# A change to a kernel

A Trainium2 kernel in raw Bass. Each change is traced through the code before it is run; then its result is given, and at the end why.

## The inputs

From the reference program:

~~~python
kernel_name = 'mk_flamingo_gated_d2_seqx_r8_1cfba3'
~~~

The reference program's inputs, by name, type and shape:

~~~text
x: float32 [8, 128, 128]
ctx_1024: float32 [8, 77, 128]
mask_BxSxS2_bk1: bool [8, 128, 77]
g_xattn: float32 [2]
g_ffn: float32 [2]
L0_xattn_W_merge: float32 [128, 128]
L0_xattn_b_merge: float32 [128]
L0_ffn_dw_kernel: float32 [128, 1, 3]
L0_ffn_dw_bias: float32 [128]
L0_ffn_pw_w: float32 [128, 128]
L0_ffn_pw_b: float32 [128]
L0_ffn_router_w: float32 [8, 128]
L0_ffn_router_b: float32 [8]
L0_ffn_expert_w: float32 [8, 128, 128]
L0_ffn_expert_b: float32 [8, 128]
L0_ffn_out_w: float32 [128, 128]
L0_ffn_out_b: float32 [128]
L0_ffn_norm_w: float32 [128]
L0_ffn_ff_down_w: float32 [32, 128]
L0_ffn_ff_down_b: float32 [32]
L0_ffn_ff_up_w: float32 [128, 32]
L0_ffn_ff_up_b: float32 [128]
L1_xattn_W_q: float32 [128, 128]
L1_xattn_b_q: float32 [128]
L1_xattn_W_k: float32 [128, 128]
L1_xattn_b_k: float32 [128]
L1_xattn_W_v: float32 [128, 128]
L1_xattn_b_v: float32 [128]
L1_ffn_router_w: float32 [64, 128]
L1_ffn_correction_bias: float32 [64]
L1_ffn_up_w: float32 [64, 128, 64]
L1_ffn_down_w: float32 [64, 64, 128]
L1_ffn_shared_up_w: float32 [128, 256]
L1_ffn_shared_down_w: float32 [256, 128]
~~~

## The kernel

This version passes the check below. Parts that the changes do not touch are left out, as marked.

~~~python
from contextlib import ExitStack
import concourse.bass as bass
from concourse import mybir
F32 = mybir.dt.float32
F32R = mybir.dt.float32r
U8 = mybir.dt.uint8
ALU = mybir.AluOpType
ACT = mybir.ActivationFunctionType
AX_X = mybir.AxisListType.X
P = 128
NEG_INF = -1e9
PAD = -3.0e38
PICKED = 3.0e38
IS_PICKED = 1.0e38
def columns(**widths):
    at, out = 0, {}
    for name, width in widths.items():
        out[name] = slice(at, at + width)
        at += width
    return out, at
def layout(D, E0, E1, HID, KD):
    cols = columns(merge_T=D, wk=D, wv=D, bk=1, wq_T=D, bq=1, pw_T=D, dwk=KD, dwb=1, pwb=1, r0_T=E0, outw_T=D,
                   ffd_T=HID, r1_T=E1)
    rows = columns(gates=4, b_merge=D, r0b=E0, out_b=D, norm_w=D, ff_up_b=D, b_v=D, r1b=E1)
    return cols, rows
def flamingo_kernel(nc, x, ctx_tok, ctx_T, mask, w_cols, w_rows, expert_T, expert_b, ff_up, up_w, down_w, out):
    L, B, D = x.shape
    LK = ctx_tok.shape[0]
    E0 = expert_T.shape[1] // D
    HID = ff_up.shape[0]
    E1, HI, SH = 64, 64, 256
    KD = 3
    (C, _), (R, NR) = layout(D, E0, E1, HID, KD)
    T = 4
    HALVES = B // T
    N = T * P
    G8 = 8
    EG = E1 // G8
    TOPG = 4
    GW = 512
    EPG = GW // HI
    JB = GW // P
    GROUPS = 1 + E1 * HI // GW
    SHARED_J = SH // P
    U = HALVES * JB
    SCALE = float(D) ** -0.5
    assert L == P and D == P and LK <= P and N == 512 and 2 * E1 == P
    assert (GROUPS - 3) % 2 == 0
    with ExitStack() as ctx:
        def sb(name, shape, dt=F32):
            return ctx.enter_context(nc.sbuf_tensor(name, shape, dt))
        def halves(name, shape, dt=F32):
            return [sb(f"{name}{h}", shape, dt) for h in range(HALVES)]
        early_r = sb("early_r", [P, 8 * N], F32R)
        taken = {"early_r": 0}
        def carve(arena, shape):
            size = 1
            for n in shape[1:]:
                size *= n
            at = taken[arena.name]
            taken[arena.name] = at + size
            assert at + size <= arena.shape[1]
            ap = arena[0:shape[0], at:at + size]
            if len(shape) == 3:
                ap = ap.rearrange("p (a b) -> p a b", b=shape[2])
            return ap
# ... lines 67 to 70 left out
        W = sb("W", [P, w_cols.shape[1]])
        rows = sb("rows", [P, NR])
# ... lines 73 to 76 left out
        NB = E0 * P + N
# ... lines 78 to 96 left out
        featT = halves("featT", [P, N])
        KT = halves("KT", [P, T * LK])
        WK = halves("WK", [P, T * LK])
        bqK = halves("bqK", [1, T * LK])
        V = halves("V", [LK, T, P])
# ... lines 102 to 106 left out
        G = halves("G", [LK, T, P])
# ... lines 108 to 111 left out
        y_hi = [carve(early_r, [P, N]) for _ in range(HALVES)]
        y_lo = [carve(early_r, [P, N]) for _ in range(HALVES)]
        lv = halves("lv", [P, T, 16])
        top = halves("top", [P, T, 32])
        mr = halves("mr", [P, T, 16])
        mid = halves("mid", [P, T])
        rw = halves("rw", [P, T, E0])
# ... lines 119 to 148 left out
        banks = [ctx.enter_context(nc.psum_tensor(f"bank{n}", [P, 512], F32)) for n in range(8)]
        z_bank, c_bank, acc_bank, T_bank = banks[0:2], banks[2:4], banks[4:6], banks[6:8]
        def F(p, n):
            return banks[4 * p + n]
        def tiles(ap):
            return ap.rearrange("p (t n) -> p t n", t=T)
        per = {
# ... lines 156 to 169 left out
        sems = {name: ctx.enter_context(nc.semaphore(name)) for name in per}
        def sem(name):
            return ctx.enter_context(nc.semaphore(name))
# ... lines 173 to 176 left out
        grows_ready, exp_rounded, exp_split, dve_chain = sem("grows_ready"), sem("exp_rounded"), sem("exp_split"), sem("dve_chain")
        ew_pool, ew_dve = sem("ew_pool"), sem("ew_dve")
# ... lines 179 to 182 left out
        def dve_chunks(n):
            return (n + DVE_SHARE // 2) // DVE_SHARE
        def wait_weighted(eng, n):
            if dve_chunks(n + 1) > dve_chunks(n):
                eng.wait_ge(ew_dve, dve_chunks(n + 1))
            else:
                eng.wait_ge(ew_pool, n + 1 - dve_chunks(n + 1))
        def ez_bank(p, c):
            return F(p, (0, 1, 3)[c % 3])
        def weight_chunk(engine, p, c):
            t, half = divmod(c, 2)
            return engine.tensor_tensor(
                ew[:, t % 2, half * 512:(half + 1) * 512].rearrange("p (e o) -> p e o", o=P),
                es[:, (p * 2 * T + c) % 3, :].rearrange("p (e o) -> p e o", o=P),
                rw[p][:, t, half * 4:half * 4 + 4].unsqueeze(2).broadcast_to([P, 4, P]), ALU.mult)
        def wait(eng, name, p, k=None):
            eng.wait_ge(sems[name], p * per[name] + (per[name] if k is None else k))
        def signal(instruction, name):
            instruction.then_inc(sems[name], 1)
        STAGES = 22
        DVE_SHARE = 4
        def run_stages(front):
            for k in range(STAGES):
                for p in range(HALVES):
                    front(k, p)
        def run_groups(eng, group):
            group(1, 1)
            with eng.Fori(0, (GROUPS - 3) // 2) as i:
                group(i * 2 + 2, 0)
                group(i * 2 + 3, 1)
            group(GROUPS - 1, 0)
        SHARED_UNITS = HALVES * SHARED_J
        AHEAD = 4
        def base(q):
            if isinstance(q, int):
                return SHARED_UNITS + (q - 1) * U if q else 0
            return q * U + (SHARED_UNITS - U)
        def later(n, k):
            return not isinstance(n, int) or n >= k
        def group_columns(q):
            if isinstance(q, int):
                at = SH + (q - 1) * GW if q else 0
                return slice(at, at + (GW if q else SH))
            return bass.ds(q * GW + (SH - GW), GW)
# ... lines 227 to 243 left out
        def _(pool):
# ... lines 245 to 252 left out
            pool.wait_ge(ident_ready, 1)
            nc.gpsimd.tensor_tensor(pick[:], ident[:, 0:E1], ident[:, E1:], ALU.add).then_inc(ident_ready, 1)
            nc.gpsimd.memset(neg_inf[:], NEG_INF).then_inc(consts_ready, 1)
            nc.gpsimd.memset(ones2f[:], 1.0).then_inc(consts_ready, 1)
            def power(n, p):
                wait(pool, f"ln_var{n}", p)
                signal(nc.gpsimd.tensor_tensor(rstd[p][:], veps[p][:], neg_half[:], ALU.pow), f"ln_rstd{n}")
            def first_weights(q):
                pool.wait_ge(up_loaded, 16)
                pool.wait_ge(down_loaded, 16)
                w = group_columns(q)
                n = w.stop - w.start
                for hi, lo, src, ready in ((wu_hi, wu_lo, up_sb, wu_ready), (wd_hi, wd_lo, down_sb, wd_ready)):
                    nc.gpsimd.tensor_copy(hi[q][:, 0:n], src[:, w]).then_inc(ready, 1)
                    pool.wait_ge(ready, q * 2 + 1)
                    nc.gpsimd.tensor_tensor(lo[q][:, 0:n], src[:, w], hi[q][:, 0:n].bitcast(F32),
                                            ALU.subtract).then_inc(ready, 1)
            def add_row(dst, src, n, name):
                signal(nc.gpsimd.tensor_tensor(dst, src, grows[:, n:n + 1, :].broadcast_to([P, T, P]), ALU.add), name)
            def front(k, p):
                if k == 0:
# ... lines 274 to 279 left out
                    else:
                        pool.wait_ge(gates_ready, 1)
                        for n, (name, gate) in enumerate((("b_merge", 0), ("ff_up_b", 2), ("b_v", 1))):
                            nc.gpsimd.tensor_scalar(grows[:, n, :], rows[:, R[name]], tg[:, gate:gate + 1], None,
                                                    ALU.mult).then_inc(grows_ready, 1)
                        pool.wait_ge(exp_rounded, 2)
                        nc.gpsimd.tensor_tensor(exp_lo[:], expT[:], exp_hi[:].bitcast(F32), ALU.subtract).then_inc(exp_split, 1)
                elif k == 2:
                    if p == 0:
# ... lines 289 to 291 left out
                elif k == 3:
                    if p == 0:
                        nc.gpsimd.tensor_tensor(eb2[:], eb2[:].bitcast(F32), neg_row1[:].broadcast_to([2, NB]),
                                                ALU.mult).then_inc(exp_split, 1)
                        pool.wait_ge(exp_split, 2)
                        nc.gpsimd.tensor_tensor(eb2[:], eb2[:].bitcast(F32), eb[:], ALU.add).then_inc(exp_split, 1)
                elif k == 5:
                    power(1, p)
# ... lines 300 to 302 left out
                elif k == 12:
                    wait(pool, "h_ready", p)
                    signal(nc.gpsimd.tensor_scalar(cv[p][:], hp[p][:], tg[:, 2:3], None, ALU.mult), "gh_ready")
                    wait(pool, "gh_ready", p)
                    signal(nc.gpsimd.tensor_tensor(xb[p][:], xb[p][:], cv[p][:], ALU.add), "x1h_ready")
                elif k == 9:
                    wait(pool, "rw_ready", p)
                    for c in range(2 * T):
                        n = p * 2 * T + c
# ... lines 312 to 326 left out
                elif k == 18:
                    power(4, p)
                    if p == 1:
                        first_weights(1)
                        nc.gpsimd.tensor_copy(sel[1][:].rearrange("p (e i) -> p e i", i=HI),
                                              pick[:, 0:EPG].unsqueeze(2).broadcast_to([P, EPG, HI])).then_inc(sel_ready, 1)
            def unit(n, r):
                pool.wait_ge(hid_done, n + 1)
                pool.wait_ge(squared, n + 1)
                if later(n, 4):
                    pool.wait_ge(down_done, n - 3)
                nc.gpsimd.tensor_tensor(hid_lo[r % 4][:], hid[r % 2][:], hid_hi[r % 4][:].bitcast(F32),
                                        ALU.subtract).then_inc(lo_done, 1)
            def group(q, parity):
                for r in range(U):
                    unit(base(q) + r, r)
            run_stages(front)
            for r in range(SHARED_UNITS):
                unit(r, r)
            run_groups(pool, group)
        @block.scalar
        def _(act):
            act.dma_start(rows[:], w_rows.broadcast_to([P, NR])).then_inc(rows_loaded, 16)
            act.dma_start(ctxT[:], ctx_T).then_inc(attn_w_loaded, 16)
            act.dma_start(mask_in[:], mask).then_inc(attn_w_loaded, 16)
            act.dma_start(expT[:], expert_T).then_inc(expT_loaded, 16)
            act.dma_start(eb[:], expert_b.broadcast_to([2, NB])).then_inc(expT_loaded, 16)
            act.wait_ge(rows_loaded, 16)
            nc.scalar.activation(tg[:], rows[:, R["gates"]], ACT.Tanh).then_inc(gates_ready, 1)
            def table(n, function):
                nc.scalar.activation(unused[:, n:n + 1], tg[:, 0:1], function)
            def expert_silu(p, c):
                n = p * 2 * T + c
                wait(act, "ez_done", p, c + 1)
                if n >= 3:
                    wait_weighted(act, n - 3)
                signal(nc.scalar.activation(es[:, n % 3, :], ez_bank(p, c)[:], ACT.Silu), "ez_silu")
            def front(k, p):
                if k == 1:
                    wait(act, "q_T", p)
                    signal(nc.scalar.copy(featT[p][:], F(p, 0)[:]), "qT_copied")
                    if p == 0:
                        act.wait_ge(expT_loaded, 32)
                        nc.scalar.copy(exp_hi[:], expT[:]).then_inc(exp_rounded, 1)
                        nc.scalar.copy(eb2[:], eb[:]).then_inc(exp_rounded, 1)
                elif k == 4:
                    wait(act, "kv_done", p)
                    signal(nc.scalar.activation(KT[p][:], F(p, 2)[:, 0:T * LK], ACT.Identity, bias=W[:, C["bk"]]), "kv_copied")
                    signal(nc.scalar.copy(V[p][:], tiles(F(p, 3)[0:LK, :])), "kv_copied")
                    if p == 1:
                        table(4, ACT.Silu)
# ... lines 378 to 380 left out
                        last = nc.scalar.activation(att[p][:, t, :], att[p][:, t, :], ACT.Exp, bias=nmx[p][:, t:t + 1],
                                                    accum_out=total[p][:, t:t + 1])
                    signal(last, "att_exp")
                elif k == 6:
                    wait(act, "wk_done", p)
                    signal(nc.scalar.copy(WK[p][:], F(p, 0)[:, 0:T * LK]), "wk_copied")
                    signal(nc.scalar.copy(bqK[p][:], F(p, 3)[0:1, 0:T * LK]), "wk_copied")
                elif k == 3:
                    wait(act, "G_done", p)
                    signal(nc.scalar.copy(G[p][:], tiles(F(p, 0)[0:LK, :])), "G_copied")
                elif k == 5:
                    wait(act, "u_T", p)
                    signal(nc.scalar.copy(ucv[p][:, :, KD - 1:], tiles(F(p, 2)[:])), "uT_copied")
                elif k == 7:
                    wait(act, "pw_done", p)
                    signal(nc.scalar.activation(featT[p][:], F(p, 1)[:], ACT.Silu, bias=W[:, C["pwb"]]), "pw_silu")
                    wait(act, "y_ready", p)
                    signal(nc.scalar.copy(y_hi[p][:], featT[p][:]), "y_rounded")
                elif k == 8:
                    expert_silu(0, p)
                    wait(act, "lmid_ready", p)
                    signal(nc.scalar.activation(rw[p][:], rw[p][:], ACT.Tanh), "ltanh")
                elif k == 9:
                    for c in range(0 if p else 2, 2 * T):
                        expert_silu(p, c)
                elif k == 10:
                    wait(act, "comb_T", p)
                    signal(nc.scalar.copy(featT[p][:], F(p, 2)[:]), "comb_copied")
                elif k == 11:
                    wait(act, "hp_done", p)
                    for t in range(T):
                        last = nc.scalar.activation(cv[p][:, t, :], F(p, 0)[:, t * P:(t + 1) * P], ACT.Square, scale=float(D) ** -0.5,
                                                    accum_out=total[p][:, t:t + 1])
                    signal(last, "ssq_ready")
                    if p == 1:
                        table(0, ACT.Gelu)
                elif k == 12:
                    wait(act, "h_T", p)
                    signal(nc.scalar.copy(featT[p][:], F(p, 1)[:]), "hT_copied")
                elif k == 13:
                    wait(act, "ffd_done", p)
                    signal(nc.scalar.activation(gl[p][:], F(p, 2)[0:HID, :], ACT.Gelu, bias=ffu[:, P:P + 1]), "gelu_ready")
                    if p == 1:
                        table(1, ACT.Exp)
                elif k == 15:
                    wait(act, "q2_T", p)
                    signal(nc.scalar.copy(featT[p][:], F(p, 1)[:]), "q2T_copied")
                elif k == 16:
                    wait(act, "max2_ready", p)
# ... lines 430 to 433 left out
                elif k == 17:
                    wait(act, "P_T", p)
                    signal(nc.scalar.copy(G[p][:], tiles(F(p, 1)[0:LK, :])), "PT_copied")
                    if p == 1:
                        table(2, ACT.Sigmoid)
                elif k == 18:
                    wait(act, "xf_T", p)
                    signal(nc.scalar.copy(featT[p][:], F(p, 1)[:]), "xfT_copied")
                    signal(nc.scalar.copy(x_hi[p][:], F(p, 1)[:]), "xf_rounded")
                elif k == 19:
                    wait(act, "logits1", p)
                    signal(nc.scalar.activation(sg[p][:], tiles(F(p, 0)[:, 0:T * E1]), ACT.Sigmoid), "sigmoid")
                    if p == 1:
                        table(3, ACT.Sqrt)
                        for h in range(HALVES):
                            wait(act, "x3_T", h)
                            signal(nc.scalar.copy(featT[h][:], F(h, 2)[:]), "x3T_copied")
                elif k == 20:
                    wait(act, "c_ready", p)
# ... lines 453 to 457 left out
            def rounded(n, r):
                act.wait_ge(u_done, n + 1)
                if later(n, 4):
                    act.wait_ge(down_done, n - 3)
                nc.scalar.activation(hid_hi[r % 4][:], u[r % 4][:], ACT.Square).then_inc(squared, 1)
            def positive(n, r):
                act.wait_ge(z_done, n + 1)
                act.wait_ge(u_done, n - 3)
                nc.scalar.activation(relu[r % 4][:], z_bank[r % 2][:], ACT.Relu).then_inc(relu_done, 1)
# ... lines 467 to 484 left out
            def shared():
                for r in range(SHARED_UNITS):
                    act.wait_ge(z_done, r + 1)
                    nc.scalar.activation(u[r % 4][:], z_bank[r % 2][:], ACT.Relu).then_inc(u_done, 1)
                    act.wait_ge(u_done, r + 1)
                    if r >= 2:
                        act.wait_ge(lo_done, r - 1)
                    nc.scalar.activation(hid[r % 2][:], u[r % 4][:], ACT.Square).then_inc(hid_done, 1)
                    rounded(r, r)
# ... lines 494 to 506 left out
        def _(dve):
            V_ = nc.vector
            chain = [0]
            def mark(instruction):
                chain[0] += 1
                instruction.then_inc(dve_chain, 1)
            def own():
                dve.wait_ge(dve_chain, chain[0])
            def link(instruction):
                mark(instruction)
                own()
            def residual(n, p):
                if n == 0:
                    dve.wait_ge(x_loaded[p], 16)
                    return
                if n == 1:
                    wait(dve, "Y_done", p)
                    wait(dve, "xb_ready", p)
                    signal(V_.scalar_tensor_tensor(xr[p][:], tiles(F(p, 1)[:]), tg[:, 0:1], xb[p][:], ALU.mult, ALU.add), "x1_ready")
                elif n == 3:
                    wait(dve, "ffu_done", p)
                    wait(dve, "x1h_ready", p)
                    signal(V_.scalar_tensor_tensor(xr[p][:], tiles(F(p, 0)[:]), tg[:, 2:3], xb[p][:], ALU.mult, ALU.add), "x2_ready")
                elif n == 4:
                    wait(dve, "H_done", p)
                    wait(dve, "x2b_ready", p)
                    for t in range(T):
                        last = V_.scalar_tensor_tensor(xr[p][:, t, :], F(p, 2)[:, t * P:(t + 1) * P], rs[p][:, t:t + 1],
                                                       xb[p][:, t, :], ALU.mult, ALU.add)
                    signal(last, "x3_ready")
            READY = {1: "x1_ready", 3: "x2_ready", 4: "x3_ready"}
            def stream(n, p):
                return x_in[:, p * T:(p + 1) * T, :] if n == 0 else xr[p]
            def stats(n, p, tiles_):
                for t in tiles_:
                    mark(V_.bn_stats(bn[p][:, t, :], stream(n, p)[:, t, :]))
                return chain[0]
            def aggregate(p):
                for t in range(T):
                    mark(V_.bn_aggr(mv[p][:, t, :], bn[p][:, t, :]))
                return chain[0]
            def variances(n):
# ... lines 549 to 553 left out
                dve.wait_ge(dve_chain, counted)
                counted = aggregate(0)
                if n:
                    wait(dve, READY[n], 1)
                stats(n, 1, range(1))
                dve.wait_ge(dve_chain, counted)
                signal(V_.tensor_scalar(veps[0][:], mv[0][:, :, 1], 1e-5, None, ALU.add), f"ln_var{n}")
                dve.wait_ge(dve_chain, stats(n, 1, range(1, T)))
                dve.wait_ge(dve_chain, aggregate(1))
                signal(V_.tensor_scalar(veps[1][:], mv[1][:, :, 1], 1e-5, None, ALU.add), f"ln_var{n}")
            def normalise(p, src, n, name):
                wait(dve, f"ln_rstd{n}", p)
                for t in range(T):
                    last = V_.tensor_scalar(tok[p][:, t, :], src[:, t, :], mv[p][:, t, 0:1], rstd[p][:, t:t + 1],
                                            ALU.subtract, ALU.mult)
                signal(last, name)
            def row(name):
                return rows[:, R[name]].unsqueeze(1).broadcast_to([P, T, P])
            def front(k, p):
                x_p = x_in[:, p * T:(p + 1) * T, :]
                if k == 0:
                    if p == 0:
                        variances(0)
                    normalise(p, x_p, 0, "q_ready")
                elif k == 1:
                    if p == 1:
                        dve.wait_ge(ident_ready, 3)
                        dve.wait_ge(consts_ready, 2 + 5 * HALVES)
                        mark(V_.tensor_copy(ident_r[:], ident[:]))
                        mark(V_.tensor_copy(ones2[:], ones2f[:]))
                elif k == 2:
                    wait(dve, "scores", p)
                    link(V_.tensor_scalar(att[p][:], tiles(F(p, 1)[:, 0:T * LK]), SCALE, None, ALU.mult))
                    link(V_.copy_predicated(att[p][:], mask_in[:, p * T:(p + 1) * T, :], neg_inf[:]))
                    link(V_.tensor_reduce(mx[p][:], att[p][:], AX_X, ALU.max))
                    signal(V_.tensor_scalar(nmx[p][:], mx[p][:], -1.0, None, ALU.mult), "max_ready")
                elif k == 3:
                    wait(dve, "att_exp", p)
                    link(V_.reciprocal(rs[p][:], total[p][:]))
                    signal(V_.tensor_tensor(att[p][:], att[p][:], rs[p][:].unsqueeze(2).broadcast_to([P, T, LK]), ALU.mult), "att_ready")
                elif k == 4 and p == 1:
                    variances(1)
                elif k == 5:
                    normalise(p, xr[p], 1, "u_ready")
                elif k == 6:
                    wait(dve, "uT_copied", p)
                    dwk = C["dwk"].start
                    dve.wait_ge(ffn_w_loaded, 32)
                    link(V_.tensor_scalar(cv[p][:], ucv[p][:, :, KD - 1:], W[:, dwk + KD - 1:dwk + KD], W[:, C["dwb"]], ALU.mult, ALU.add))
                    link(V_.scalar_tensor_tensor(cv[p][:], ucv[p][:, :, 1:1 + P], W[:, dwk + 1:dwk + 2], cv[p][:], ALU.mult, ALU.add))
                    signal(V_.scalar_tensor_tensor(cv[p][:], ucv[p][:, :, 0:P], W[:, dwk:dwk + 1], cv[p][:], ALU.mult, ALU.add), "conv_ready")
                elif k == 7:
                    wait(dve, "pw_silu", p)
                    signal(V_.tensor_tensor(tiles(featT[p][:]), tiles(featT[p][:]), ucv[p][:, :, KD - 1:], ALU.add), "y_ready")
                    wait(dve, "y_rounded", p)
                    signal(V_.tensor_tensor(y_lo[p][:], featT[p][:], y_hi[p][:].bitcast(F32), ALU.subtract), "y_split")
                elif k == 8:
                    wait(dve, "logits0", p)
                    link(V_.tensor_tensor(lv[p][:, :, 0:E0], tiles(F(p, 2)[:, 0:T * E0]),
                                          rows[:, R["r0b"]].unsqueeze(1).broadcast_to([P, T, E0]), ALU.add))
                    for t in range(T):
                        mark(V_.max(top[p][:, t, 0:8], lv[p][:, t, 0:E0]))
                    own()
                    link(V_.tensor_tensor(mid[p][:], top[p][:, :, 0], top[p][:, :, 1], ALU.add))
                    signal(V_.scalar_tensor_tensor(rw[p][:], mid[p][:].unsqueeze(2).broadcast_to([P, T, E0]), -0.5,
                                                   lv[p][:, :, 0:E0], ALU.mult, ALU.add), "lmid_ready")
                    for t in range(T):
                        mark(V_.match_replace(mr[p][:, t, :], top[p][:, t, :].rearrange("p (a b) -> p a b", b=8)[:, :, 0:2],
                                              lv[p][:, t, :], PICKED))
                    own()
                    wait(dve, "ltanh", p)
                    link(V_.tensor_scalar(rw[p][:], rw[p][:], 0.5, 0.5, ALU.mult, ALU.add))
                    signal(V_.scalar_tensor_tensor(rw[p][:], mr[p][:, :, 0:E0], IS_PICKED, rw[p][:], ALU.is_ge, ALU.mult), "rw_ready")
                elif k == 9:
                    for t in range(T):
                        for c in (2 * t, 2 * t + 1):
                            n = p * 2 * T + c
                            if dve_chunks(n + 1) > dve_chunks(n):
                                wait(dve, "ez_silu", p, c + 1)
                                if n >= 4:
                                    dve.wait_ge(sems["tile_summed"], n // 2 - 1)
                                weight_chunk(V_, p, c).then_inc(ew_dve, 1)
                        for n in (p * 2 * T + 2 * t, p * 2 * T + 2 * t + 1):
                            wait_weighted(dve, n)
                        signal(V_.tensor_reduce(tok[p][:, t, :], ew[:, t % 2, :].rearrange("p (e o) -> p o e", o=P), AX_X, ALU.add),
                               "tile_summed")
                elif k == 11:
                    wait(dve, "ssq_ready", p)
                    signal(V_.tensor_scalar(veps[p][:], total[p][:], 1e-6, None, ALU.add), "ln_var2")
                elif k == 12:
                    wait(dve, "ln_rstd2", p)
                    for t in range(T):
                        last = V_.scalar_tensor_tensor(hp[p][:, t, :], F(p, 0)[:, t * P:(t + 1) * P], rstd[p][:, t:t + 1], rows[:, R["norm_w"]],
                                                       ALU.mult, ALU.mult)
                    signal(last, "h_ready")
                elif k == 13 and p == 1:
                    variances(3)
                elif k == 14:
                    normalise(p, xr[p], 3, "q2_ready")
                elif k == 16:
                    wait(dve, "scores2", p)
                    link(V_.tensor_reduce(mx[p][:], tiles(F(p, 0)[:, 0:T * LK]), AX_X, ALU.max))
                    signal(V_.tensor_scalar(nmx[p][:], mx[p][:], -SCALE, None, ALU.mult), "max2_ready")
                elif k == 17:
                    wait(dve, "exp2", p)
                    link(V_.reciprocal(rs[p][:], total[p][:]))
                    link(V_.tensor_scalar(rs[p][:], rs[p][:], tg[:, 1:2], None, ALU.mult))
                    if p == 1:
                        variances(4)
                elif k == 18:
                    normalise(p, xr[p], 4, "xf_ready")
                elif k == 19:
                    wait(dve, "xf_rounded", p)
                    signal(V_.tensor_tensor(x_lo[p][:], F(p, 1)[:], x_hi[p][:].bitcast(F32), ALU.subtract), "x_split")
                elif k == 20 and p == 1:
                    route()
            def route():
                both = range(HALVES)
                for p in both:
                    wait(dve, "sigmoid", p)
                    link(V_.tensor_tensor(sfc[p][:], sg[p][:], rows[:, R["r1b"]].unsqueeze(1).broadcast_to([P, T, E1]), ALU.add))
                    width = T * E1
                    pairs = sfc[p][:].rearrange("p t (n b) -> p (t n) b", b=2)
                    best[p], second[p] = ko[p][:, 0:width // 2], ko[p][:, width // 2:width]
                    mark(V_.tensor_tensor(best[p], pairs[:, :, 0], pairs[:, :, 1], ALU.max))
                    mark(V_.tensor_tensor(second[p], pairs[:, :, 0], pairs[:, :, 1], ALU.min))
                at, width = T * E1, T * E1 // 2
                for _ in range(2):
                    half = width // 2
                    new = {}
                    for step in range(2):
                        own()
                        for p in both:
                            b = best[p].rearrange("p (n b) -> p n b", b=2)
                            c = second[p].rearrange("p (n b) -> p n b", b=2)
                            parts = [ko[p][:, at + i * half:at + (i + 1) * half] for i in range(4)]
                            if step == 0:
                                mark(V_.tensor_tensor(parts[0], b[:, :, 0], b[:, :, 1], ALU.max))
                                mark(V_.tensor_tensor(parts[1], b[:, :, 0], b[:, :, 1], ALU.min))
                                mark(V_.tensor_tensor(parts[2], c[:, :, 0], c[:, :, 1], ALU.max))
                            else:
                                mark(V_.tensor_tensor(parts[3], parts[1], parts[2], ALU.max))
                                new[p] = (parts[0], parts[3])
                    for p in both:
                        best[p], second[p] = new[p]
                    at, width = at + 4 * half, half
                own()
                for p in both:
                    mark(V_.tensor_tensor(gv[p][:, :, 0:G8], best[p].rearrange("p (t g) -> p t g", g=G8),
# ... lines 703 to 728 left out
                for p in both:
                    mark(V_.scalar_tensor_tensor(sc[p][:], sc[p][:], IS_PICKED, sg[p][:], ALU.is_ge, ALU.mult))
                own()
                for p in both:
                    mark(V_.tensor_reduce(total[p][:], sc[p][:], AX_X, ALU.add))
                own()
                for p in both:
                    mark(V_.tensor_scalar(total[p][:], total[p][:], 1e-20, None, ALU.add))
                own()
                for p in both:
                    mark(V_.reciprocal(rs[p][:], total[p][:]))
                own()
                for p in both:
                    signal(V_.scalar_tensor_tensor(sc[p][:], sc[p][:], 2.5, rs[p][:].unsqueeze(2).broadcast_to([P, T, E1]),
                                                   ALU.mult, ALU.mult), "c_ready")
                for p in both:
                    wait(dve, "sc_ready", p)
                    signal(V_.tensor_tensor(c_parts[p][:, :, E1:], sfc[p][:], c_parts[p][:, :, 0:E1].bitcast(F32), ALU.subtract),
                           "c_split")
            def rest(q, slot, hi, lo, src, ready):
                dve.wait_ge(ready, q * 2 + 1)
                V_.tensor_tensor(lo[slot][:], src[:, group_columns(q)], hi[slot][:].bitcast(F32), ALU.subtract).then_inc(ready, 1)
            def hidden(n, r):
                dve.wait_ge(u_done, n + 1)
                dve.wait_ge(lo_done, n - 1)
                V_.tensor_tensor(hid[r % 2][:], u[r % 4][:], u[r % 4][:], ALU.mult).then_inc(hid_done, 1)
            def group(q, parity):
                last = isinstance(q, int) and q + 1 == GROUPS
                for r in range(U):
                    n = base(q) + r
# ... lines 759 to 761 left out
                    dve.wait_ge(hid_done, n - 3)
                    V_.tensor_tensor(u[r % 4][:], relu[r % 4][:], c_bank[r % 2][:], ALU.mult).then_inc(u_done, 1)
                    if r > 0 or not (isinstance(q, int) and q == 1):
                        hidden(n - 1, r - 1)
                    if r == 3 and not last:
                        rest(q + 1, 1 - parity, wu_hi, wu_lo, up_sb, wu_ready)
                    if r == 6 and not last:
                        rest(q + 1, 1 - parity, wd_hi, wd_lo, down_sb, wd_ready)
            run_stages(front)
            run_groups(dve, group)
            hidden(base(GROUPS) - 1, U - 1)
            for p in range(HALVES):
                dve.wait_ge(down_done, base(GROUPS - 1) + (p + 1) * JB)
                wait(dve, "x3T_copied", p)
                signal(V_.scalar_tensor_tensor(x_out[p][:], acc_bank[p][:], tg[:, 3:4], featT[p][:], ALU.mult, ALU.add), "out_ready")
        @block.tensor
        def _(pe):
            mm = nc.tensor.matmul
            def transposes(dst, src, rows_=P):
                for t in range(T):
                    last = nc.tensor.transpose(dst[0:rows_, t * P:(t + 1) * P], src[:, t, :], ident[:])
                return last
            def split3(dst, a, b, start=True, stop=True):
                mm(dst, a[0], b[0], start=start, stop=False)
                mm(dst, a[0], b[1], start=False, stop=False)
                return mm(dst, a[1], b[0], start=False, stop=stop)
            def expert_chunk(p, c):
                t, half = divmod(c, 2)
                ts, cols = slice(t * P, (t + 1) * P), slice(half * 512, (half + 1) * 512)
                if c == 0:
                    pe.wait_ge(exp_split, 3)
                    wait(pe, "y_split", p)
                    wait(pe, "wk_copied", p)
                if c >= 3:
                    wait(pe, "ez_silu", p, c - 2)
                mm(ez_bank(p, c)[:], ones2[:], eb2[:, cols], start=True, stop=False)
                signal(split3(ez_bank(p, c)[:], (y_hi[p][:, ts], y_lo[p][:, ts]), (exp_hi[:, cols], exp_lo[:, cols]), start=False), "ez_done")
            def front(k, p):
                if k == 0:
                    if p == 0:
                        pe.wait_ge(ident_ready, 3)
                    wait(pe, "q_ready", p)
                    signal(transposes(F(p, 0), tok[p]), "q_T")
                elif k == 1:
                    if p == 0:
                        pe.wait_ge(attn_w_loaded, 64)
                    wait(pe, "qT_copied", p)
                    for t in range(T):
                        n = p * T + t
                        last = mm(F(p, 1)[:, t * LK:(t + 1) * LK], featT[p][:, t * P:(t + 1) * P], ctxT[:, n * LK:(n + 1) * LK],
                                  start=True, stop=True)
                    signal(last, "scores")
                elif k == 2:
                    kT = ctxT[:, p * T * LK:(p + 1) * T * LK]
                    mm(F(p, 2)[:, 0:T * LK], W[:, C["wk"]], kT, start=True, stop=True)
                    for t in range(T):
                        last = mm(F(p, 3)[0:LK, t * P:(t + 1) * P], kT[:, t * LK:(t + 1) * LK], W[:, C["wv"]], start=True, stop=True)
                    signal(last, "kv_done")
                elif k == 3:
                    wait(pe, "att_ready", p)
                    for t in range(T):
                        last = mm(F(p, 0)[0:LK, t * P:(t + 1) * P], att[p][:, t, :], W[:, C["merge_T"]], start=True, stop=True)
                    signal(last, "G_done")
                elif k == 4:
                    wait(pe, "G_copied", p)
                    for t in range(T):
                        last = mm(F(p, 1)[:, t * P:(t + 1) * P], ctx_in[:, p * T + t, :], G[p][:, t, :], start=True, stop=True)
                    signal(last, "Y_done")
                elif k == 5:
                    wait(pe, "u_ready", p)
                    wait(pe, "kv_copied", p)
                    signal(transposes(F(p, 2), tok[p]), "u_T")
                elif k == 6:
                    mm(F(p, 0)[:, 0:T * LK], W[:, C["wq_T"]], KT[p][:], start=True, stop=True)
                    signal(mm(F(p, 3)[0:1, 0:T * LK], W[:, C["bq"]], KT[p][:], start=True, stop=True), "wk_done")
                    wait(pe, "conv_ready", p)
                    signal(mm(F(p, 1)[:], W[:, C["pw_T"]], cv[p][:].rearrange("p t s -> p (t s)"), start=True, stop=True), "pw_done")
                elif k == 7:
                    wait(pe, "y_ready", p)
                    for t in range(T):
                        last = mm(F(p, 2)[:, t * E0:(t + 1) * E0], featT[p][:, t * P:(t + 1) * P], W[:, C["r0_T"]], start=True, stop=True)
                    signal(last, "logits0")
                    if p == 0:
                        expert_chunk(0, 0)
                elif k == 9:
                    for c in range(1 - p, 2 * T):
                        expert_chunk(p, c)
                elif k == 10:
                    wait(pe, "tile_summed", p)
                    signal(transposes(F(p, 2), tok[p]), "comb_T")
                    wait(pe, "ez_silu", p)
                    mm(F(p, 0)[:], ones2[:], eb2[:, E0 * P:], start=True, stop=False)
                    for t in range(T):
                        ts = slice(t * P, (t + 1) * P)
                        mm(F(p, 0)[:, ts], y_hi[p][:, ts], ident_r[:], start=False, stop=False)
                        mm(F(p, 0)[:, ts], y_lo[p][:, ts], ident_r[:], start=False, stop=False)
                    wait(pe, "comb_copied", p)
                    for t in range(T):
                        ts = slice(t * P, (t + 1) * P)
                        last = mm(F(p, 0)[:, ts], featT[p][:, ts], W[:, C["outw_T"]], start=False, stop=t == T - 1)
                    signal(last, "hp_done")
                elif k == 11:
                    wait(pe, "h_ready", p)
                    signal(transposes(F(p, 1), hp[p]), "h_T")
                elif k == 12:
                    wait(pe, "hT_copied", p)
                    signal(mm(F(p, 2)[0:HID, :], W[:, C["ffd_T"]], featT[p][:], start=True, stop=True), "ffd_done")
                elif k == 13:
                    wait(pe, "gelu_ready", p)
                    for t in range(T):
                        last = mm(F(p, 0)[:, t * P:(t + 1) * P], gl[p][:, t * P:(t + 1) * P], ffu[:, 0:P], start=True, stop=True)
                    signal(last, "ffu_done")
                elif k == 14:
                    if p == 0:
                        for h in range(HALVES):
                            wait(pe, "x2_ready", h)
                            mm(F(h, 0)[:, 0:T * LK], ones2f[0:1, :], bqK[h][:], start=True, stop=False)
                    wait(pe, "q2_ready", p)
                    signal(transposes(F(p, 1), tok[p]), "q2_T")
                elif k == 15:
                    wait(pe, "q2T_copied", p)
                    for t in range(T):
                        ks = slice(t * LK, (t + 1) * LK)
                        last = mm(F(p, 0)[:, ks], featT[p][:, t * P:(t + 1) * P], WK[p][:, ks], start=False, stop=t == T - 1)
                    signal(last, "scores2")
                elif k == 16:
                    wait(pe, "exp2", p)
                    signal(transposes(F(p, 1), att[p], LK), "P_T")
                elif k == 17:
                    wait(pe, "PT_copied", p)
                    for t in range(T):
                        last = mm(F(p, 2)[:, t * P:(t + 1) * P], G[p][:, t, :], V[p][:, t, :], start=True, stop=True)
                    signal(last, "H_done")
                elif k == 18:
                    wait(pe, "xf_ready", p)
                    signal(transposes(F(p, 1), tok[p]), "xf_T")
                elif k == 19:
                    wait(pe, "xfT_copied", p)
                    for t in range(T):
                        last = mm(F(p, 0)[:, t * E1:(t + 1) * E1], featT[p][:, t * P:(t + 1) * P], W[:, C["r1_T"]], start=True, stop=True)
                    signal(last, "logits1")
                    if p == 1:
# ... lines 904 to 908 left out
            LAG = 4
            def raise_unit(q, slot, r, blocks):
                p, j = divmod(r, blocks)
                n = base(q) + r
                js = slice(j * P, (j + 1) * P)
                if later(n, SHARED_UNITS + 2):
                    pe.wait_ge(relu_done, n - SHARED_UNITS - 1)
                elif n >= 2:
                    pe.wait_ge(u_done, n - 1)
                split3(z_bank[r % 2][:], (wu_hi[slot][:, js], wu_lo[slot][:, js]), (x_hi[p][:], x_lo[p][:])).then_inc(z_done, 1)
            def weights(q, slot, r):
                p, j = divmod(r, JB)
                n = base(q) + r
                if later(n, SHARED_UNITS + 2):
                    pe.wait_ge(u_done, n - 1)
                if isinstance(q, int) and q == 1 and j == 0:
                    wait(pe, "cT_ready", p)
                mm(c_bank[r % 2][:], sel[slot][:, j * P:(j + 1) * P], c_T[p][:], start=True, stop=True).then_inc(c_done, 1)
            def down(n, slot, r, blocks):
                p, j = divmod(r, blocks)
                pe.wait_ge(lo_done, n + 1)
                js = slice(j * P, (j + 1) * P)
                split3(acc_bank[p][:], (wd_hi[slot][:, js], wd_lo[slot][:, js]), (hid_hi[r % 4][:], hid_lo[r % 4][:]),
                       start=isinstance(n, int) and n < SHARED_UNITS and j == 0,
                       stop=isinstance(n, int) and n >= base(GROUPS - 1) and j == blocks - 1).then_inc(down_done, 1)
            def group(q, parity):
                first = isinstance(q, int) and q == 1
# ... lines 936 to 969 left out
def kernel(**inputs):
# ... lines 971 to 975 left out
    D = g["x"].shape[2]
    E0, E1 = g["L0_ffn_expert_w"].shape[0], g["L1_ffn_up_w"].shape[0]
    HID, KD = g["L0_ffn_ff_down_w"].shape[0], g["L0_ffn_dw_kernel"].shape[2]
    (C, _), (R, _) = layout(D, E0, E1, HID, KD)
# ... lines 980 to 991 left out
    HI = g["L1_ffn_up_w"].shape[2]
    B = g["x"].shape[0]
# ... lines 994 to 1008 left out
    for name in arrays:
        a = arrays[name] = _np.ascontiguousarray(arrays[name])
        args.append(nc.dram_tensor(name, a.shape, _mybir.dt.from_np(a.dtype), kind="ExternalInput").ap())
    out = nc.dram_tensor("out_T", (D, B * g["x"].shape[1]), _mybir.dt.float32, kind="ExternalOutput").ap()
# ... lines 1013 to 1016 left out
~~~

## The check

Each version is built for the chip and then run in the instruction-level simulator with its race detector on. The run must end, and the outputs must be finite and agree with the reference within bounds. A version can fail by a data race, a semaphore race, a deadlock, NaN or inf, wrong values, a read of memory that it has not written, or a refusal by the build. The simulator fills memory that was never written with NaN and refuses most reads of bytes that still belong to an earlier tile. The race detector takes semaphore waits and drains, with what follows from them, as order. Queue order serves between TensorE's matmuls and transposes, except in the row-tile case below; on another engine it does not order a compute instruction's write after an earlier compute instruction's read, whatever the distance. It also counts as data races, when nothing orders them, two engines on one PSUM bank and 32-partition quadrant, reads included; two matmuls from different row tiles of one tiling mode into one bank and quadrant; and two Pool instructions in which different Q7 cores both read or both write the same 16 partitions, the cores being counted from each operand's start partition. A wait on an engine's compute instruction covers its earlier compute instructions. Most reads of SBUF or PSUM bytes last written under another tensor's name are refused, padding included.

## Change 1, to the kernel above

~~~diff
--- before.py
+++ after.py
@@ -355,6 +355,9 @@
             nc.scalar.activation(tg[:], rows[:, R["gates"]], ACT.Tanh).then_inc(gates_ready, 1)
             def table(n, function):
                 nc.scalar.activation(unused[:, n:n + 1], tg[:, 0:1], function)
+            def tanh0(p):
+                wait(act, "lmid_ready", p)
+                signal(nc.scalar.activation(rw[p][:], rw[p][:], ACT.Tanh), "ltanh")
             def expert_silu(p, c):
                 n = p * 2 * T + c
                 wait(act, "ez_done", p, c + 1)
@@ -396,13 +399,14 @@
                     signal(nc.scalar.activation(featT[p][:], F(p, 1)[:], ACT.Silu, bias=W[:, C["pwb"]]), "pw_silu")
                     wait(act, "y_ready", p)
                     signal(nc.scalar.copy(y_hi[p][:], featT[p][:]), "y_rounded")
-                elif k == 8:
-                    expert_silu(0, p)
-                    wait(act, "lmid_ready", p)
-                    signal(nc.scalar.activation(rw[p][:], rw[p][:], ACT.Tanh), "ltanh")
+                elif k == 8 and p == 0:
+                    expert_silu(0, 0)
+                    tanh0(0)
                 elif k == 9:
-                    for c in range(0 if p else 2, 2 * T):
+                    for c in range(1 - p, 2 * T):
                         expert_silu(p, c)
+                        if p == 0 and c == 3:
+                            tanh0(1)
                 elif k == 10:
                     wait(act, "comb_T", p)
                     signal(nc.scalar.copy(featT[p][:], F(p, 2)[:]), "comb_copied")
@@ -569,6 +573,27 @@
                 signal(last, name)
             def row(name):
                 return rows[:, R[name]].unsqueeze(1).broadcast_to([P, T, P])
+            def y_rest(p):
+                wait(dve, "y_rounded", p)
+                signal(V_.tensor_tensor(y_lo[p][:], featT[p][:], y_hi[p][:].bitcast(F32), ALU.subtract), "y_split")
+            def top2_before(p):
+                wait(dve, "logits0", p)
+                link(V_.tensor_tensor(lv[p][:, :, 0:E0], tiles(F(p, 2)[:, 0:T * E0]),
+                                      rows[:, R["r0b"]].unsqueeze(1).broadcast_to([P, T, E0]), ALU.add))
+                for t in range(T):
+                    mark(V_.max(top[p][:, t, 0:8], lv[p][:, t, 0:E0]))
+                own()
+                link(V_.tensor_tensor(mid[p][:], top[p][:, :, 0], top[p][:, :, 1], ALU.add))
+                signal(V_.scalar_tensor_tensor(rw[p][:], mid[p][:].unsqueeze(2).broadcast_to([P, T, E0]), -0.5,
+                                               lv[p][:, :, 0:E0], ALU.mult, ALU.add), "lmid_ready")
+                for t in range(T):
+                    mark(V_.match_replace(mr[p][:, t, :], top[p][:, t, :].rearrange("p (a b) -> p a b", b=8)[:, :, 0:2],
+                                          lv[p][:, t, :], PICKED))
+                own()
+            def top2_after(p):
+                wait(dve, "ltanh", p)
+                link(V_.tensor_scalar(rw[p][:], rw[p][:], 0.5, 0.5, ALU.mult, ALU.add))
+                signal(V_.scalar_tensor_tensor(rw[p][:], mr[p][:, :, 0:E0], IS_PICKED, rw[p][:], ALU.is_ge, ALU.mult), "rw_ready")
             def front(k, p):
                 x_p = x_in[:, p * T:(p + 1) * T, :]
                 if k == 0:
@@ -605,25 +630,14 @@
                 elif k == 7:
                     wait(dve, "pw_silu", p)
                     signal(V_.tensor_tensor(tiles(featT[p][:]), tiles(featT[p][:]), ucv[p][:, :, KD - 1:], ALU.add), "y_ready")
-                    wait(dve, "y_rounded", p)
-                    signal(V_.tensor_tensor(y_lo[p][:], featT[p][:], y_hi[p][:].bitcast(F32), ALU.subtract), "y_split")
+                    if p == 0:
+                        y_rest(0)
                 elif k == 8:
-                    wait(dve, "logits0", p)
-                    link(V_.tensor_tensor(lv[p][:, :, 0:E0], tiles(F(p, 2)[:, 0:T * E0]),
-                                          rows[:, R["r0b"]].unsqueeze(1).broadcast_to([P, T, E0]), ALU.add))
-                    for t in range(T):
-                        mark(V_.max(top[p][:, t, 0:8], lv[p][:, t, 0:E0]))
-                    own()
-                    link(V_.tensor_tensor(mid[p][:], top[p][:, :, 0], top[p][:, :, 1], ALU.add))
-                    signal(V_.scalar_tensor_tensor(rw[p][:], mid[p][:].unsqueeze(2).broadcast_to([P, T, E0]), -0.5,
-                                                   lv[p][:, :, 0:E0], ALU.mult, ALU.add), "lmid_ready")
-                    for t in range(T):
-                        mark(V_.match_replace(mr[p][:, t, :], top[p][:, t, :].rearrange("p (a b) -> p a b", b=8)[:, :, 0:2],
-                                              lv[p][:, t, :], PICKED))
-                    own()
-                    wait(dve, "ltanh", p)
-                    link(V_.tensor_scalar(rw[p][:], rw[p][:], 0.5, 0.5, ALU.mult, ALU.add))
-                    signal(V_.scalar_tensor_tensor(rw[p][:], mr[p][:, :, 0:E0], IS_PICKED, rw[p][:], ALU.is_ge, ALU.mult), "rw_ready")
+                    if p == 0:
+                        top2_before(0)
+                        top2_after(0)
+                    else:
+                        y_rest(1)
                 elif k == 9:
                     for t in range(T):
                         for c in (2 * t, 2 * t + 1):
@@ -637,6 +651,10 @@
                             wait_weighted(dve, n)
                         signal(V_.tensor_reduce(tok[p][:, t, :], ew[:, t % 2, :].rearrange("p (e o) -> p o e", o=P), AX_X, ALU.add),
                                "tile_summed")
+                        if p == 0 and t == 0:
+                            top2_before(1)
+                        if p == 0 and t == 1:
+                            top2_after(1)
                 elif k == 11:
                     wait(dve, "ssq_ready", p)
                     signal(V_.tensor_scalar(veps[p][:], total[p][:], 1e-6, None, ALU.add), "ln_var2")
@@ -785,6 +803,11 @@
                 mm(dst, a[0], b[0], start=start, stop=False)
                 mm(dst, a[0], b[1], start=False, stop=False)
                 return mm(dst, a[1], b[0], start=False, stop=stop)
+            def logits0(p):
+                wait(pe, "y_ready", p)
+                for t in range(T):
+                    last = mm(F(p, 2)[:, t * E0:(t + 1) * E0], featT[p][:, t * P:(t + 1) * P], W[:, C["r0_T"]], start=True, stop=True)
+                signal(last, "logits0")
             def expert_chunk(p, c):
                 t, half = divmod(c, 2)
                 ts, cols = slice(t * P, (t + 1) * P), slice(half * 512, (half + 1) * 512)
@@ -836,16 +859,14 @@
                     signal(mm(F(p, 3)[0:1, 0:T * LK], W[:, C["bq"]], KT[p][:], start=True, stop=True), "wk_done")
                     wait(pe, "conv_ready", p)
                     signal(mm(F(p, 1)[:], W[:, C["pw_T"]], cv[p][:].rearrange("p t s -> p (t s)"), start=True, stop=True), "pw_done")
-                elif k == 7:
-                    wait(pe, "y_ready", p)
-                    for t in range(T):
-                        last = mm(F(p, 2)[:, t * E0:(t + 1) * E0], featT[p][:, t * P:(t + 1) * P], W[:, C["r0_T"]], start=True, stop=True)
-                    signal(last, "logits0")
-                    if p == 0:
-                        expert_chunk(0, 0)
+                elif k == 7 and p == 0:
+                    logits0(0)
+                    expert_chunk(0, 0)
                 elif k == 9:
                     for c in range(1 - p, 2 * T):
                         expert_chunk(p, c)
+                        if p == 0 and c == 2:
+                            logits0(1)
                 elif k == 10:
                     wait(pe, "tile_summed", p)
                     signal(transposes(F(p, 2), tok[p]), "comb_T")
~~~

### Trace

1. The diff, hunk by hunk.
 - ACT gains `tanh0(p)`: it waits `lmid_ready`, rewrites `rw[p]` in place and increments `ltanh`.
 - ACT stage 8 now runs for p=0 only: silu chunk 0, then `tanh0(0)`. Stage 9 runs silu chunks 1..7 for p=0 and 0..7 for p=1, with `tanh0(1)` after chunk 3 of p=0.
 - DVE gains `y_rest` (`y_lo`, `y_split`), `top2_before` (`lv`, `top`, `mid`, `rw`, `mr`, `lmid_ready`) and `top2_after` (`rw`, `rw_ready`).
 - DVE stage 7 keeps `y_rest(0)`. Stage 8 does top2 for p=0, then `y_rest(1)`.
 - DVE stage 9, p=0: `top2_before(1)` after tile 0 and `top2_after(1)` after tile 1.
 - PE gains `logits0(p)` into `F(p, 2)`. Stage 7 runs for p=0 only, and `logits0(1)` follows expert chunk 2 of p=0.

2. Silu coverage. The old order was chunk 0 and chunk 1 at stage 8, then 2..7. The new order is chunk 0 at stage 8, then `range(1 - p, 8)` = 1..7 for p=0, and 0..7 for p=1. That makes eight `ez_silu` per half in the same order. Stage 8 with p=1 matches no ACT branch. The counts stand.

3. PSUM for the moved logits. `F(1, 2)` is bank 6. The p=0 expert chunks use `F(0, (0,1,3)[c%3])`, banks 0, 1 and 3, and the p=1 chunks use banks 4, 5 and 7. Bank 6 was last read by ACT's `uT_copied` copy. `logits0(1)` waits `y_ready` for p=1, which DVE issues after `wait(dve, "uT_copied", 1)` in stage 6. DVE then reads bank 6 under `logits0`. The next write there is the `comb_T` transposes of p=1, behind all `tile_summed` of p=1, which DVE gives after `top2_before(1)` and its own waits. No conflict appears.

4. Does anything overwrite `featT[1]` while `logits0(1)` or `y_rest(1)` still reads it? The next writer is ACT's `comb_copied` for p=1, after `comb_T`. PE increments that after `logits0(1)` in its queue, and the Trainium skill states that matmuls complete in program order. PE also passed `wait(pe, "y_split", 1)` in chunk (1,0), so the DVE subtract is finished as well. Both reads are covered.

5. Possible cycle around `tanh0(1)`. ACT silu n=3 needs `wait_weighted(act, 0)`. `dve_chunks(n)` is (n+2)//4, giving 0,0,1,1,1,1,2 for n=0..6, so DVE takes chunks 1, 5, 9 and 13, and Pool takes chunk 0. Pool needs `rw_ready` for p=0, given by `top2_after(0)` after `ltanh` 1, which ACT gives in stage 8. ACT then waits `lmid_ready` 2. DVE reaches it after tile 0, which needs silu 0 and 1 only, and after `logits0` 2. PE gives that after chunk 2, which needs no silu. Tile 1 needs chunks 2 and 3, whose silus precede `tanh0(1)`. `top2_after(1)` needs `ltanh` 2, which ACT gives without needing tile 1. Silu 4 follows, needing DVE chunk 1, already done. The run goes on; no cycle.

6. `y_split` for p=1 moved behind top2 of p=0. PE waits for it only in chunk (1,0), after all p=0 chunks. `y_rounded` 2 comes from ACT stage 7, before `expert_silu(0, 0)`. This is reachable, and `y_split` is still incremented in half order.

7. `tanh0(1)` rewrites `rw[1]` after `lmid_ready`, and DVE rewrites it after `ltanh`. The two multiplications by DVE in `top2_after` are separated by `link`. The `match_replace` results are waited by `own()` before use. Inside each helper the chains are whole.

8. Now the removed neighbours. Which wait makes DVE's last write of `rw[0]` complete before DVE itself reads `rw[0]`? The write is
 `signal(V_.scalar_tensor_tensor(rw[p][:], mr[p][:, :, 0:E0], IS_PICKED, rw[p][:], ...), "rw_ready")`.
 It increments `rw_ready`, not `dve_chain`. The first DVE reader is `weight_chunk(V_, 0, 1)`, which takes `rw[0][:, 0, 4:8]`.

9. In the old text, stage 8 for p=1 lay between them. Its first `link(...)` issued an instruction later than the `rw[0]` write and waited for it on `dve_chain`. A wait on an engine's compute instruction covers its earlier compute instructions, so the `rw[0]` write was ordered by accident of that block.

10. In the new text the DVE queue between them holds `wait y_rounded` 2, the `y_lo[1]` subtract (increments `y_split`, not waited by DVE), then in stage 9, c=0: n=0, `dve_chunks(1)` = `dve_chunks(0)` = 0, nothing. At c=1: n=1, 1 > 0, so `wait(dve, "ez_silu", 0, 2)`. The guard `if n >= 4` is false, so there is no `tile_summed` wait. Then `weight_chunk` is issued.

11. Does `ez_silu` 2 imply the write transitively? It is ACT's silu 1, behind `ez_done` 2 and ACT's `tanh0(0)`. `ez_done` 2 is PE chunk (0,1), with no wait at c=1; chunk (0,0) waited on `exp_split`, `y_split` 1 and `wk_copied`. `tanh0(0)` waited `lmid_ready` 1, older than the final `rw[0]` write. ACT's silu n=1 has no `wait_weighted` since n < 3. Nothing in this chain depends on `rw_ready` 1 or on `y_split` 2. `y_rounded` 2 also descends from stage 7. The last `dve_chain` wait is the `link` on the 0.5/0.5 `tensor_scalar`, one instruction before the write. Hence no semaphore path exists.

12. Could one intervening instruction suffice? The Trainium skill (VectorE, DRAIN section) says DRAIN does not make a same-engine read after write safe, though it measured that one intervening DVE op removed the stale read. The `y_lo[1]` subtract is such an op. The check, however, takes semaphore waits and drains as order, and there is neither here. The silicon result need not be stale, but the detector has an unordered write and read on `rw[0]`.

13. The same question for later chunks. n=5 waits `tile_summed` ≥ 1, a DVE instruction after the `rw[0]` write. n=9 (p=1) waits `tile_summed` ≥ 3; `top2_after(1)` follows tile_summed 2 and precedes 3, so `rw[1]` is covered. Pool waits `rw_ready`. Only n=1 is exposed.

14. Weighing: bank use, counts, buffer reuse and progress all close on printed waits. The left-out lines of Pool stage 9 cannot order DVE's chunk 1, because DVE waits on nothing from Pool before it. The forecast is a data race on `rw[0]` between the final DVE gating write and DVE's weighting of chunk 1, present on every schedule. The remaining doubt is whether the detector accepts a Vector read after write at one instruction's distance.

Verdict before the run: it fails with a data race (chance of passing: 15 in 100).

### Result

The version failed with a data race.

~~~text
RaceCondition: Single-core race (core 0)
READ(rw0) without proper synchronization with prior op WRITE(rw0) which is DVE instruction #90, but this READ is only synchronized with DVE instructions through #89.
Prior Instruction I-1034 : DVE TensorScalarPtr wait:S[dve_chain]>=57 out=[dt.float32@rw0_set:[[32, 128], [1, 32]]] in=[dt.float32@mr0_set:[[64, 128], [16, 4], [1, 8]], 100000000000000000000000000000000000000, dt.float32@rw0_set:[[32, 128], [1, 32]]] op0=AluOpType.is_ge reverse0=False op1=AluOpType.mult reverse1=False apply_transpose=False is_tensor_scalar_addr=False is_scalar_tensor_tensor=True is_tensor_tensor_scan=False negate_second_output=False  update:S[rw_ready]++1
Current Instruction I-1038 : DVE TensorTensor wait:S[ez_silu]>=2 out=[dt.float32@ew_set+512:[[2048, 128], [1, 512]]] in=[dt.float32@es_set+512:[[1536, 128], [1, 512]], dt.float32@rw0_set+4:[[32, 128], [1, 4], [0, 128]]] op=AluOpType.mult  update:S[ew_dve]++1
~~~

## Trying a fix

Steps 8 to 11 found this fault: I-1034, DVE #90, is the final `rw0` write (`rw_ready`), and I-1038 is `weight_chunk(V_, 0, 1)`, ordered only through #89. A wait on `rw_ready` at stage 9 orders the read and keeps `y_rest(1)` ahead of it.

~~~diff
--- before.py
+++ after.py
@@ -640,4 +640,5 @@
                         y_rest(1)
                 elif k == 9:
+                    wait(dve, "rw_ready", p)
                     for t in range(T):
                         for c in (2 * t, 2 * t + 1):
~~~

The new wait covers the last gating write of each half before any DVE chunk of that half. Both increments are issued earlier in DVE's own queue and need nothing from stage 9 of the same half, so no cycle arises. The helper and count are those that Pool already uses. No data moves and no count changes; the remaining doubt is a second fault in the moved blocks that the first race hid. Chance of passing: 90 in 100.

The patched version passed the check.

The run confirms that `rw_ready` gives the missing order and that no second fault lay behind the race; it was a check run, not one on a chip. The patch cures the fault and keeps every move of the change. It gives up only DVE's freedom to reach chunk 1 before its own gating write completes. At p=1 the wait repeats order that chunk 9's `tile_summed` wait already gives.

## Why change 1 failed

The rule comes from the check and is borne out by the message: DVE queue order does not make a read after a write safe. Before the change, the stage 8 block for p=1 gave the order through its `dve_chain` waits.

For the chip the Trainium skill says that the DRAIN does not make a same-engine read after a write safe, but that in its measured cases one intervening DVE op removed the stale read. The `y_lo[1]` subtract is such an op, though this operand shape was not measured, so harm on a chip is unclear.

The trace in hindsight. The forecast was right, and by the real cause. Steps 8 to 11 decided it, and they hold: the message puts `rw_ready` on the write and `ez_silu` >= 2 on the read.

Step 14 says too widely that DVE waits on nothing from Pool before chunk 1, since `normalise` waits on Pool's `ln_rstd1` in stage 5. Between the `rw[0]` write and chunk 1 there is no such wait, so its conclusion stands. It also says too much with "all close on printed waits": the counts in `per` and most of Pool's stage 9 loop are left out, so those findings rest partly on lines that are not shown.

The result settles step 14's doubt: the detector does not accept the distance of one instruction. Step 12's question about the silicon stays open. The patched version passed with one added wait, which agrees with the trace's finding that counts, banks, buffer reuse and progress close. In the deciding steps the order of DVE's own queue did not rest on left-out lines.

To carry over. When a block is moved out from between a write and a read of the same buffer on one engine other than TensorE, check whether that block's waits were the only order between them, above all where the write increments a semaphore that only other engines wait on.
